# Two attention layers, a GCN layer and a GIN layer over a graph

A Trainium2 kernel in raw Bass, and a series of changes to it. Each change is traced through the code, then its result is given.

The kernel splits 206250 edges into 403 groups of 512 and 6250 nodes into 49 windows of 128, and each layer walks 451 steps that pair a group with a window. The sync engine loads edge arrays, features and parameters and stores the node tables; GPSIMD gathers table rows for each group into the eight-slot ring `rows` and scatter-adds first-pass rows into the DRAM tables `sums`. The vector engine builds one-hot matrices and scores, the tensor engine transposes and multiplies them into the eight PSUM banks, and the scalar engine applies activations and copies out of PSUM. Most step buffers have two halves chosen by step parity. The engines are ordered by explicit semaphores, and in the loops the targets are computed from the step, batch or ring count.

## The inputs

The reference program's inputs, by name, type and shape:

~~~text
x: float32 [6250, 64]
src: int32 [206250]
dst: int32 [206250]
edge_attr_64: float32 [206250, 64]
edge_attr_8: float32 [206250, 8]
edge_weight: float32 [206250]
L1_gnn_W1: float32 [64, 64]
L1_gnn_a1_src: float32 [64]
L1_gnn_a1_dst: float32 [64]
L1_gnn_b1: float32 [64]
L1_gnn_W2: float32 [64, 64]
L1_gnn_a2_src: float32 [64]
L1_gnn_a2_dst: float32 [64]
L1_gnn_b2: float32 [64]
L2_gnn_weight: float32 [64, 64]
L2_gnn_bias: float32 [64]
L3_gnn_W1: float32 [64, 64]
L3_gnn_b1: float32 [64]
L3_gnn_W2: float32 [64, 64]
L3_gnn_b2: float32 [64]
~~~

## The kernel

This version passes the check below. Parts that the changes do not touch are left out, as marked.

~~~python
from contextlib import ExitStack
import concourse.bass as bass
import numpy as np
from concourse import mybir
NODES, EDGES, DIM = 6250, 206250, 64
def graph_chain(nc, x, src, dst, edge_attr, edge_weight, weights, out):
    f32, i32 = mybir.dt.float32, mybir.dt.int32
    ALU = mybir.AluOpType
    ACT = mybir.ActivationFunctionType
    AX = mybir.AxisListType
    P = 128
    G = 4
    GROUP = P * G
    GROUPS = -(-EDGES // GROUP)
    REPEATED = GROUPS * GROUP - EDGES
    WINDOWS = -(-NODES // P)
    LAST_ROWS = NODES - (WINDOWS - 1) * P
    STEPS = GROUPS + WINDOWS - 1
    CUTS = WINDOWS - 1
    PADDED = WINDOWS * P
    TAB = 512
    RING = 8
    NOWHERE = -20000.0
    SUMS = 8
    SUM_ROWS = PADDED + P
    SLOPE, EPS = 0.2, 1e-5
    BATCH = 7
    C = DIM + 2
    (w_g1, as1, ad1, b_g1, w_g2, as2, ad2, b_g2, w_gcn, b_gcn, w_i1, b_i1, w_i2, b_i2) = weights
    sums = [nc.dram_tensor(f"sums{t}", [SUM_ROWS, DIM + 1], f32).ap() for t in range(SUMS)]
    table1 = nc.dram_tensor("table1", [PADDED, C], f32).ap()
    table2 = nc.dram_tensor("table2", [PADDED, C], f32).ap()
    table3 = nc.dram_tensor("table3", [PADDED, DIM], f32).ap()
    table4 = nc.dram_tensor("table4", [PADDED, DIM], f32).ap()
    sorted_edges = nc.dram_tensor("sorted_edges", [EDGES, 4], i32).ap()
    sorted_attr = nc.dram_tensor("sorted_attr", [EDGES, DIM], f32).ap()
    with ExitStack() as ctx:
        def sb(name, shape, dt=f32):
            return ctx.enter_context(nc.sbuf_tensor(name, shape, dt))[tuple([slice(None)] * len(shape))]
        def sem(name):
            return ctx.enter_context(nc.semaphore(name))
# ... lines 42 to 48 left out
        V = sb("V", [P, WINDOWS, DIM])
# ... lines 50 to 93 left out
        idx_ring = sb("idx_ring", [P, 2, 4 * G], i32)
        stageT = sb("stageT", [DIM, BATCH * P])
        stage = sb("stage", [P, BATCH, DIM])
        local = sb("local", [P, STEPS, G])
        local_noself = sb("local_noself", [P, STEPS, G])
        src_col = sb("src_col", [P, 2, G])
        wgt_col = sb("wgt_col", [P, 2, G])
        weighed = sb("weighed", [P, G * P])
        sum_msg = sb("sum_msg", [P, 2, G * DIM])
        scratch = rows[:, :, :].rearrange("p r f -> p (r f)")
        iota_tab = sb("iota_tab", [P, TAB])
        big_zero = sb("big_zero", [P, SUM_ROWS // P * (DIM + 1)])
        banks = [ctx.enter_context(nc.psum_tensor(f"bank{i}", [P, 512], f32)) for i in range(8)]
        edges_in = sem("edges_in")
        x_in = sem("x_in")
        weight_in = sem("weight_in")
        params = sem("params")
        cleared = sem("cleared")
        counted = sem("counted")
        totals = sem("totals")
        stepped = sem("stepped")
        step_rows = sem("step_rows")
        tables_up = sem("tables_up")
        x_up = sem("x_up")
        ident_up = sem("ident_up")
# ... lines 119 to 121 left out
        w_up = sem("w_up")
        summed_in = sem("summed_in")
        least = {p: sem(f"{p}_least") for p in ("gat1", "gat2")}
        least_row = {p: sem(f"{p}_least_row") for p in ("gat1", "gat2")}
        least_one = {p: sem(f"{p}_least_one") for p in ("gat1", "gat2")}
        least_all = {p: sem(f"{p}_least_all") for p in ("gat1", "gat2")}
        spread = sem("spread")
        rooted = sem("rooted")
        pool_turn = sem("pool_turn")
        pe_turn = sem("pe_turn")
        sp_turn = sem("sp_turn")
        out_ready = sem("out_ready")
        consts = sem("consts")
        chain = sem("chain")
        act_chain = sem("act_chain")
        pe_chain = sem("pe_chain")
        stored = sem("stored")
        zeroed = sem("zeroed")
        sum_in = [sem(f"sum_in{i}") for i in range(2)]
        out_done = sem("out_done")
        block = ctx.enter_context(nc.Block())
        def need(engine, semaphore, value):
            if not isinstance(value, int) or value > 0:
                engine.wait_ge(semaphore, value)
        def walk(engine, step):
            step(0, 0, 0)
            step(1, 1, 0)
            with engine.Fori(1, (STEPS - 1) // 2) as i:
                for s in range(2):
                    step(2 * i + s, s, i)
            step(STEPS - 1, 0, (STEPS - 1) // 2)
        def entry(engine, k, field, top_value):
            return engine.value_load(steps_i[0:1, bass.ds(k, 1), field:field + 1], min_val=0, max_val=top_value)
        def window_of(engine, k):
            return entry(engine, k, 0, WINDOWS - 1)
        def slot_of(engine, k):
            return entry(engine, k, 2, RING - 1)
        by_g = lambda ap, n: ap.rearrange("p (g n) -> p g n", g=G)
        STAGES = ("gat1", "gat2", "gcn", "gin1", "gin2")
        PASSES = ("gat1", "gat2", "gcn", "gin")
# ... lines 162 to 177 left out
        att = {n: sem(f"att_{n}") for n in (
            "oh", "masked", "source", "turned", "turned_max", "ohT", "top_step", "score", "leaky", "pair",
            "drop", "top", "factor", "picked", "escore", "eleaky", "ediff", "eclamp", "prob", "scaled",
            "summed", "acc")}
        plain = {n: sem(f"plain_{n}") for n in ("oh", "summed", "acc", "added", "msg")}
        walked = {"gat1": 0, "gat2": STEPS, "gcn": 0, "gin": STEPS}
        staged_before = {s: i * (WINDOWS // BATCH) for i, s in enumerate(STAGES)}
        before = {p: i for i, p in enumerate(PASSES)}
        slot_uses = [len(range(r, GROUPS, RING)) for r in range(RING)]
        used = {"gat1": att["scaled"], "gat2": att["scaled"], "gcn": plain["summed"], "gin": plain["added"]}
        used_before = {"gat1": 0, "gat2": STEPS, "gcn": 0, "gin": 0}
        dst_groups = lambda a: a[0:(GROUPS - 1) * GROUP].rearrange("(e p g) -> p e g", p=P, g=G)
        last_group = lambda a: a[EDGES - GROUP:EDGES].rearrange("(p g) -> p g", g=G)
        @block.sync
        def _(sp):
            def load_edges(tile, source, semaphore):
                sp.dma_start(tile[:, 0:GROUPS - 1, :], dst_groups(source)).then_inc(semaphore, 16)
                sp.dma_start(tile[:, GROUPS - 1, :], last_group(source)).then_inc(semaphore, 16)
            load_edges(dst_i, dst, edges_in)
            load_edges(src_i, src, edges_in)
            sp.wait_ge(cleared, 3)
            sp.dma_start(V[:, 0:WINDOWS - 1, :], x[0:(WINDOWS - 1) * P, :].rearrange("(n p) f -> p n f", p=P)).then_inc(x_in, 16)
            sp.dma_start(V[0:LAST_ROWS, WINDOWS - 1, :], x[(WINDOWS - 1) * P:NODES, :]).then_inc(x_in, 16)
            load_edges(wgt, edge_weight, weight_in)
            for t in range(SUMS):
                sp.dma_start(sums[t].rearrange("(p a) f -> p (a f)", p=P), big_zero).then_inc(zeroed, 16)
            for j, b in enumerate((b_g1, b_g2, b_gcn, b_i1, b_i2)):
                sp.dma_start(bias_rows[:, j, :], b.rearrange("(o f) -> o f", o=1).broadcast_to([P, DIM])).then_inc(params, 16)
            for j, w in enumerate((w_g1, w_g2, w_gcn, w_i1, w_i2)):
                sp.dma_start(wmat[:, j, 0:DIM], w).then_inc(params, 16)
            for j, a in enumerate((as1, ad1, as2, ad2)):
                sp.dma_start(wsmall[:, j:j + 1], a.rearrange("(f o) -> f o", o=1)).then_inc(params, 16)
            for s in range(2):
                sp.wait_ge(added[s], 64 * (STEPS // 2 + (1 - s) * (STEPS % 2)))
            for t in range(SUMS):
                if t >= 2:
                    sp.wait_ge(summed_in, t - 1)
                buffer = (big, acc)[t % 2]
                sp.dma_start(buffer[:, :, 0:DIM + 1], sums[t][0:PADDED, :].rearrange("(n p) f -> p n f", p=P)).then_inc(sum_in[t % 2], 16)
            def ring(p, table, source, width):
                sp.wait_ge(table_ready[p], 1)
                sp.dma_start(table.rearrange("(n p) f -> p n f", p=P), source).then_inc(table_stored[p], 16)
                def numbers(i, b):
                    sp.dma_start(idx_ring[:, b, :], src_i[:, bass.ds(RING * i + 4 * b, 4), :].rearrange("p e g -> p (e g)")).then_inc(idx_in[b], 16)
                def report(turn, r):
                    sp.wait_ge(gathered[r], 64 * (turn + 1 + before[p] * slot_uses[r]))
                    if p == "gin":
                        sp.sem_inc(sp_turn, 1)
                        sp.wait_ge(attr_in[r], 16 * (turn + 1))
                    sp.sem_inc(rows_ready[p], 1)
                def edge_rows(i, r, last=False):
                    rows_of = edge_attr[EDGES - GROUP:EDGES, :] if last else edge_attr[bass.ds((RING * i + r) * GROUP, GROUP), :]
                    sp.dma_start(attr[:, r, :], rows_of.rearrange("(p g) f -> p (g f)", g=G)).then_inc(attr_in[r], 16)
                def take(i, r, first, tail=False, last=False):
                    if not first:
                        until = sp.value_load(freed_i[0:1, bass.ds(RING * i + r - RING, 1)], min_val=1, max_val=STEPS)
                        sp.wait_ge(used[p], until + used_before[p])
                        sp.sem_inc(slots_free, 1)
                    if p == "gin":
                        edge_rows(i, r, last)
# ... lines 238 to 259 left out
            ring("gin", table4, V[:, :, :], DIM)
            sp.wait_ge(out_ready, 1)
            sp.dma_start(out[0:(WINDOWS - 1) * P, :].rearrange("(n p) f -> p n f", p=P), V[:, 0:WINDOWS - 1, :]).then_inc(out_done, 16)
            sp.dma_start(out[(WINDOWS - 1) * P:NODES, :], V[0:LAST_ROWS, WINDOWS - 1, :]).then_inc(out_done, 16)
            sp.wait_ge(out_done, 32)
        @block.gpsimd
        def _(pool):
            def iota(tile, pattern, base, per_partition):
                nc.gpsimd.iota(tile, pattern=pattern, base=base, channel_multiplier=per_partition,
                               allow_small_or_imprecise_dtypes=True).then_inc(consts, 1)
            iota(iota_row[:], [[1, P]], 0, 0)
            iota(iota_col[:], [[1, 1]], 0, 1)
            iota(rev_row[:], [[-1, P]], P, 0)
            iota(rev_col[:], [[1, 1]], P, -1)
            iota(spare_row[:], [[1, 1]], PADDED, 1)
            iota(edge_no[:], [[1, G]], 0, G)
            iota(step_no[:], [[P, 4]], 0, 1)
            iota(cut_no[:], [[1, CUTS]], 0, 0)
            iota(iota_tab, [[1, TAB]], 0, 0)
            pool.wait_ge(zeroed, 16 * SUMS)
            def add_rows(k, s, i):
                pool.wait_ge(w0["idx"], k + 1)
                pool.wait_ge(w0["row"], k + 1)
                pool.sem_inc(pool_turn, 1)
                for g in range(G):
                    nc.gpsimd.indirect_dma_start(
                        out=sums[s * G + g], out_offset=bass.IndirectOffsetOnAxis(ap=idx[:, s, g:g + 1], axis=0),
                        in_=by_g(merged[:, s, :], DIM + 1)[:, g, :], in_offset=None,
                        compute_op=ALU.add).then_inc(added[s], 16)
            walk(pool, add_rows)
            def gather(p, table, width):
                pool.wait_ge(table_stored[p], 16)
                def batch(i, b, first, groups=4):
                    pool.wait_ge(idx_in[b], 16 * (i + 1 + before[p] * slot_uses[4 * b]))
                    for j in range(groups):
                        r = 4 * b + j
                        if not first:
                            pool.wait_ge(slots_free, RING * i + (r - RING + 1 + before[p] * (GROUPS - RING)))
                            pool.sem_inc(pool_turn, 1)
                        elif j == 0:
                            pool.sem_inc(pool_turn, 1)
                        for g in range(G):
                            nc.gpsimd.indirect_dma_start(
                                out=rows[:, r, g * width:(g + 1) * width], out_offset=None, in_=table,
                                in_offset=bass.IndirectOffsetOnAxis(ap=idx_ring[:, b, j * G + g:j * G + g + 1], axis=0),
                            ).then_inc(gathered[r], 16)
                batch(0, 0, True)
                batch(0, 1, True)
                full = GROUPS // RING
                with pool.Fori(1, full) as i:
                    batch(i, 0, False)
                    batch(i, 1, False)
                batch(full, 0, False, GROUPS - full * RING)
            gather("gat1", table1, C)
            gather("gat2", table2, C)
            gather("gcn", table3, DIM)
            gather("gin", table4, DIM)
        def node_loop(engine, body):
            body(0)
            with engine.Fori(1, WINDOWS // BATCH) as i:
                body(i)
        @block.tensor
        def _(pe):
            def transpose4(bank, tile, semaphore):
                for g in range(G):
                    last = nc.tensor.transpose(bank[:, g * P:(g + 1) * P], tile(g), ident[:])
                last.then_inc(semaphore, 1)
            pe.wait_ge(counted, CUTS)
            pe.wait_ge(ident_up, 1)
# ... lines 329 to 346 left out
            def turn0(k, s):
                need(pe, w0["ohT"], k - 1)
                pe.wait_ge(w0["oh"], k + 1)
                transpose4(banks[s], lambda g: oh[:, s, g * P:(g + 1) * P], w0["turned"])
                need(pe, w0["same"], k - 1)
                pe.wait_ge(w0["src_col"], k + 1)
                transpose4(banks[2 + s], lambda g: src_col[:, s, g:g + 1].broadcast_to([P, P]), w0["src_rows"])
            def step0(k, s, i):
# ... lines 355 to 369 left out
                last.then_inc(w0["merged"], 1)
            turn0(0, 0)
            walk(pe, step0)
            def node_stage(stage_name, j, cols, after):
                pe.wait_ge(*after)
                def body(i):
                    i = i + staged_before[stage_name]
                    need(pe, turned_sb, i)
                    pe.wait_ge(staged, i + 1)
                    pe.sem_inc(pe_turn, 1)
                    for b in range(BATCH):
                        last = nc.tensor.transpose(banks[b // 4][0:DIM, b % 4 * P:(b % 4 + 1) * P], stage[:, b, :], ident[:])
                    last.then_inc(turned, 1)
                    need(pe, collected, i)
                    pe.wait_ge(turned_sb, i + 1)
                    for b in range(BATCH):
                        last = nc.tensor.matmul(banks[2][:, b * cols:(b + 1) * cols], stageT[:, b * P:(b + 1) * P],
                                                wmat[:, j, 0:cols], start=True, stop=True)
                    last.then_inc(multiplied, 1)
                node_loop(pe, body)
            def attention(p, j, after):
# ... lines 391 to 397 left out
                def turn_oh(k, s):
                    K = k + walked[p]
                    need(pe, a["ohT"], K - 1)
                    pe.wait_ge(a["oh"], K + 1)
                    transpose4(banks[s], lambda g: oh[:, s, g * P:(g + 1) * P], a["turned"])
                def turn_masked(k, s):
                    K = k + walked[p]
                    need(pe, a["top_step"], K - 1)
                    pe.wait_ge(a["masked"], K + 1)
                    transpose4(banks[2 + s], lambda g: masked[:, s, g * P:(g + 1) * P], a["turned_max"])
                def step(k, s, i):
                    K = k + walked[p]
                    need(pe, a["eclamp"], K - 1)
                    pe.wait_ge(a["ohT"], K + 1)
                    pe.wait_ge(a["pair"], K + 1)
                    for g in range(G):
                        last = nc.tensor.matmul(banks[4 + s][:, 2 * g:2 * g + 2], ohT[:, s, g * P:(g + 1) * P], pair[:, s, :], start=True, stop=True)
# ... lines 415 to 427 left out
            def plain_walk(p):
                a = plain
                def step(k, s, i):
                    K = k + walked[p]
                    need(pe, a["acc"], K - 1)
                    pe.wait_ge(a["oh"], K + 1)
                    if p == "gcn":
                        slot = slot_of(pe, k)
                        pe.wait_ge(rows_ready[p], entry(pe, k, 3, GROUPS))
                    else:
                        pe.wait_ge(a["msg"], k + 1)
# ... lines 439 to 451 left out
        def _(act):
            def to_sbuf(k, s, a, reader):
                need(act, reader, k - 1)
                act.wait_ge(a["turned"], k + 1)
                nc.scalar.copy(ohT[:, s, :], banks[s][:, :]).then_inc(a["ohT"], 1)
            def step0(k, s, i):
                need(act, w0["merged"], k - 1)
                act.wait_ge(w0["weight"], k + 1)
                act.wait_ge(w0["picked"], k + 1)
                picked = by_g(banks[4 + s][:, 0:G * (DIM + 1)], DIM)
                out_rows = by_g(msg[:, s, :], DIM)
                for g in range(G):
                    nc.scalar.activation(out_rows[:, g, 0:DIM], picked[:, g, 0:DIM], ACT.Copy, scale=wgt_col[:, s, g:g + 1])
                nc.scalar.copy(out_rows[:, :, DIM], picked[:, :, DIM]).then_inc(w0["msg"], 1)
                if not (isinstance(k, int) and k == STEPS - 1):
                    to_sbuf(k + 1, 1 - s, w0, w0["picked"])
                need(act, added[s], 64 * i)
                act.wait_ge(w0["merged"], k + 1)
                nc.scalar.copy(merged[:, s, :], banks[6 + s][:, 0:G * (DIM + 1)]).then_inc(w0["row"], 1)
            to_sbuf(0, 0, w0, w0["picked"])
            walk(act, step0)
            def node_stage(stage_name):
                def body(i):
                    i = i + staged_before[stage_name]
                    need(act, multiplied, i)
                    act.wait_ge(turned, i + 1)
                    nc.scalar.copy(stageT[:, 0:4 * P], banks[0][0:DIM, :])
                    nc.scalar.copy(stageT[:, 4 * P:BATCH * P], banks[1][0:DIM, 0:(BATCH - 4) * P]).then_inc(turned_sb, 1)
                node_loop(act, body)
            def root(n, out_col, in_col, bias):
                act.wait_ge(spread, n)
                nc.scalar.activation(out_col, in_col, ACT.Sqrt, bias=bias).then_inc(rooted, 1)
            def attention(p):
                a = att
                node_stage(p)
                def step(k, s, i):
                    K = k + walked[p]
# ... lines 489 to 491 left out
                    act.wait_ge(a["eclamp"], K + 1)
                    nc.scalar.activation(edge4[:, s, 5, :], edge4[:, s, 4, :], ACT.Exp).then_inc(a["prob"], 1)
                    slot = slot_of(act, k)
                    need(act, a["summed"], K - 1)
# ... lines 496 to 505 left out
            def relu_walk():
                a, p = plain, "gin"
                def step(k, s, i):
                    K = k + walked[p]
                    need(act, a["summed"], K - 1)
                    act.wait_ge(a["added"], k + 1)
                    nc.scalar.activation(msg[:, s, 0:G * DIM], sum_msg[:, s, :], ACT.Relu).then_inc(a["msg"], 1)
                walk(act, step)
# ... lines 514 to 524 left out
        @block.vector
        def _(dve):
            counts = {}
            def link(instruction, semaphore=chain):
                counts[semaphore.name] = counts.get(semaphore.name, 0) + 1
                instruction.then_inc(semaphore, 1)
                dve.wait_ge(semaphore, counts[semaphore.name])
            tt, ts, stt, copy = nc.vector.tensor_tensor, nc.vector.tensor_scalar, nc.vector.scalar_tensor_tensor, nc.vector.tensor_copy
            reduce = nc.vector.tensor_reduce
            def move(out_tile, in_tile):
                return ts(out_tile, in_tile, 1.0, None, ALU.mult)
            def over(column, n, width):
                return column.unsqueeze(2).broadcast_to([P, n, width])
            link(nc.vector.memset(V[:], 0.0), cleared)
            link(nc.vector.memset(src_i[:, GROUPS, :], 0), cleared)
            link(nc.vector.memset(big_zero[:], 0.0), cleared)
            link(nc.vector.memset(ones[:], 1.0))
            link(nc.vector.memset(eps_col[:], EPS))
            link(nc.vector.memset(one_col[:], 1.0))
            link(nc.vector.memset(image[:], 1.0))
            dve.wait_ge(consts, 9)
            link(ts(ident[:], iota_row[:], iota_col[:], None, ALU.is_equal), ident_up)
            dve.wait_ge(edges_in, 64)
            link(copy(dst_f[:], dst_i[:]))
            link(ts(col[:, 0:G], edge_no[:], float(REPEATED), NOWHERE, ALU.is_lt, ALU.mult))
            link(tt(dst_f[:, GROUPS - 1, :], dst_f[:, GROUPS - 1, :], col[:, 0:G], ALU.add))
            flat = lambda t: t.rearrange("p e g -> p (e g)")
            link(tt(scratch[:, 0:GROUPS * G], flat(src_i[:, 0:GROUPS, :]), flat(dst_i[:]), ALU.is_equal))
            link(stt(flat(dst_noself[:]), scratch[:, 0:GROUPS * G], NOWHERE, flat(dst_f[:]), ALU.mult, ALU.add))
            for b in range(CUTS):
                link(ts(scratch[:, 0:GROUPS * G], flat(dst_f[:]), float(P * (b + 1)), None, ALU.is_lt, ALU.add,
                        accum_out=cuts[:, 0, b:b + 1]), counted)
            dve.wait_ge(totals, 1)
            link(ts(cuts_i[:], banks[0][:, 0:CUTS], float(-REPEATED), None, ALU.add))
            link(ts(cuts_i2[:], cuts_i[:], GROUP.bit_length() - 1, None, ALU.arith_shift_right))
            link(ts(cuts[:, 1, :], cuts_i2[:], float(GROUPS - 1), None, ALU.min))
            link(tt(cuts[:, 2, :], cuts[:, 1, :], cut_no[:], ALU.add))
            steps4 = over(step_no[:], 4, CUTS)
# ... lines 563 to 567 left out
            dve.wait_ge(step_rows, 1)
            link(copy(steps_i[:, :, 0], banks[1][:]))
            link(ts(win_base[:], banks[1][:], float(P), None, ALU.mult))
            link(tt(steps_i[:, :, 1], iota_tab[:], banks[1][:], ALU.subtract))
            link(ts(steps_i[:, :, 3], steps_i[:, :, 1], 1.0, None, ALU.add))
            link(ts(steps_i[:, :, 2], steps_i[:, :, 1], RING - 1, None, ALU.bitwise_and))
            link(tt(scratch[:, 0:TAB], iota_tab[:], banks[2][:], ALU.add))
            link(ts(freed_i[:], scratch[:, 0:TAB], 1.0, None, ALU.add), tables_up)
            dve.wait_ge(w_turned, 1)
            link(copy(wT[:].rearrange("p a b -> p (a b)"), banks[3][0:DIM, 0:2 * DIM]), wT_up)
            dve.wait_ge(w_scored, 1)
            link(copy(wmat[:, 0:2, DIM:C], banks[4][0:DIM, 0:4].rearrange("p (a b) -> p a b", a=2)), w_up)
            dve.wait_ge(x_in, 32)
            dve.wait_ge(weight_in, 32)
            link(copy(xaug[:, :, 0:DIM], V[:]), x_up)
            iota4 = iota_row[:].unsqueeze(1).broadcast_to([P, G, P])
            rev4 = rev_row[:].unsqueeze(1).broadcast_to([P, G, P])
            def ahead0(k, s):
                e = entry(dve, k, 1, GROUPS - 1)
                at = lambda t: t[:, bass.ds(e, 1), :].rearrange("p o g -> p (o g)")
                base = win_base[:, bass.ds(k, 1)]
                to = lambda t: t[:, bass.ds(k, 1), :].rearrange("p o g -> p (o g)")
                ts(to(local), at(dst_f), base, None, ALU.subtract).then_inc(w0["local"], 1)
                ts(to(local_noself), at(dst_noself), base, None, ALU.subtract).then_inc(w0["local_noself"], 1)
                need(dve, w0["src_rows"], k - 1)
                need(dve, w0["idx"], k - 1)
                move(src_col[:, s, :], at(src_i)).then_inc(w0["src_col"], 1)
                need(dve, w0["msg"], k - 1)
                move(wgt_col[:, s, :], at(wgt)).then_inc(w0["weight"], 1)
                need(dve, w0["turned"], k - 1)
                dve.wait_ge(w0["local"], k + 1)
                tt(by_g(oh[:, s, :], P), iota4, over(to(local), G, P), ALU.is_equal).then_inc(w0["oh"], 1)
            def step0(k, s, i):
                if not (isinstance(k, int) and k == STEPS - 1):
                    ahead0(k + 1, 1 - s)
                need(dve, w0["merged"], k - 1)
                dve.wait_ge(w0["src_rows"], k + 1)
                dve.wait_ge(w0["src_col"], k + 1)
                tt(by_g(masked[:, s, :], P), by_g(banks[2 + s][:, :], P), over(src_col[:, s, :], G, P), ALU.is_equal).then_inc(w0["same"], 1)
                dve.wait_ge(w0["same"], k + 1)
                need(dve, w0["first"], k)
                tt(by_g(weighed[:], P), by_g(masked[:, s, :], P), rev4, ALU.mult).then_inc(w0["weighed"], 1)
                dve.wait_ge(w0["weighed"], k + 1)
                reduce(edge4[:, s, 0, :], by_g(weighed[:], P), AX.X, ALU.max).then_inc(w0["first"], 1)
                dve.wait_ge(w0["first"], k + 1)
                ts(edge4[:, s, 1, :], edge4[:, s, 0, :], rev_col[:], None, ALU.is_equal).then_inc(w0["keep"], 1)
                dve.wait_ge(w0["keep"], k + 1)
                stt(edge4[:, s, 2, :], src_col[:, s, :], spare_row[:], edge4[:, s, 1, :], ALU.subtract, ALU.mult).then_inc(w0["at"], 1)
                need(dve, added[s], 64 * i)
                dve.wait_ge(w0["at"], k + 1)
                ts(idx[:, s, :], edge4[:, s, 2, :], spare_row[:], None, ALU.add).then_inc(w0["idx"], 1)
            ahead0(0, 0)
            walk(dve, step0)
# ... lines 621 to 626 left out
            def wait_root(instruction):
                link(instruction, spread)
                roots[0] += 1
                dve.wait_ge(rooted, roots[0])
# ... lines 631 to 634 left out
            def layer_norm(final=False):
                sq = big[:, :, 0:DIM]
                link(reduce(stat[:, 0, :], V[:], AX.X, ALU.add))
                link(ts(stat[:, 0, :], stat[:, 0, :], 1.0 / DIM, None, ALU.mult))
                link(tt(V[:], V[:], over(stat[:, 0, :], WINDOWS, DIM), ALU.subtract))
                link(tt(sq, V[:], V[:], ALU.mult))
                link(reduce(stat[:, 0, :], sq, AX.X, ALU.add))
                wait_root(ts(stat[:, 0, :], stat[:, 0, :], 1.0 / DIM, None, ALU.mult))
                link(nc.vector.reciprocal(stat[:, 0, :], stat[:, 1, :]))
                if final:
                    link(tt(V[:], V[:], over(stat[:, 0, :], WINDOWS, DIM), ALU.mult), out_ready)
                else:
                    link(tt(V[:], V[:], over(stat[:, 0, :], WINDOWS, DIM), ALU.mult))
                    link(copy(resid[:], V[:]))
            def add_bias(j):
                link(tt(V[:], V[:], bias_rows[:, j:j + 1, :].broadcast_to([P, WINDOWS, DIM]), ALU.add))
            def node_stage(name, cols, target):
                base = staged_before[name]
                def body(i):
                    need(dve, turned, i + base)
                    move(stage[:], V[:, bass.ds(BATCH * i, BATCH), :]).then_inc(staged, 1)
                    dve.wait_ge(multiplied, i + base + 1)
                    move(target[:, bass.ds(BATCH * i, BATCH), 0:cols],
                         banks[2][:, 0:BATCH * cols].rearrange("p (b c) -> p b c", b=BATCH)).then_inc(collected, 1)
                node_loop(dve, body)
                dve.wait_ge(collected, base + WINDOWS // BATCH)
            def attention(p, bias):
                a = att
                node_stage(p, C, image)
                link(copy(score_d[:], image[:, :, DIM + 1]))
                link(copy(stat[:, 0, :], image[:, :, DIM]))
                link(nc.vector.memset(image[:, :, DIM:DIM + 1], 1.0))
                link(reduce(col[:, 0:1], stat[:, 0, :], AX.X, ALU.min), least[p])
                dve.wait_ge(least_row[p], 1)
                link(reduce(col[0:1, 1:2], banks[3][0:1, 0:P], AX.X, ALU.min), least_one[p])
                dve.wait_ge(least_all[p], 1)
                link(ts(col[:, 2:3], banks[4][:, 0:1], -1.0, None, ALU.add))
                link(ts(score_d[:], score_d[:], col[:, 2:3], None, ALU.add))
                link(ts(image[:, :, DIM + 1], stat[:, 0, :], col[:, 2:3], None, ALU.subtract), table_ready[p])
                link(copy(acc[:], image[:]))
                link(tt(stat[:, 0, :], image[:, :, DIM + 1], score_d[:], ALU.add))
                link(stt(top[:], stat[:, 0, :], SLOPE, stat[:, 0, :], ALU.mult, ALU.max))
                rows_at = lambda slot: rows[:, bass.ds(slot, 1), :].rearrange("p o (g c) -> p (o g) c", g=G)
                def ahead_oh(k, s):
                    K = k + walked[p]
                    need(dve, a["summed"], K - 1)
                    tt(by_g(oh[:, s, :], P), iota4, over(local_noself[:, bass.ds(k, 1), :].rearrange("p o g -> p (o g)"), G, P),
                       ALU.is_equal).then_inc(a["oh"], 1)
                def ahead_masked(k, s):
                    K = k + walked[p]
                    slot = slot_of(dve, k)
                    dve.wait_ge(rows_ready[p], entry(dve, k, 3, GROUPS))
                    need(dve, a["escore"], K - 1)
                    move(edge4[:, s, 0, :], rows_at(slot)[:, :, DIM + 1]).then_inc(a["source"], 1)
                    need(dve, a["turned_max"], K - 1)
                    dve.wait_ge(a["oh"], K + 1)
                    dve.wait_ge(a["source"], K + 1)
                    tt(by_g(masked[:, s, :], P), by_g(oh[:, s, :], P), over(edge4[:, s, 0, :], G, P), ALU.mult).then_inc(a["masked"], 1)
                def collect(k, s):
                    K = k + walked[p]
                    n = window_of(dve, k)
                    dve.wait_ge(a["factor"], K + 1)
                    dve.wait_ge(a["summed"], K + 1)
                    need(dve, a["acc"], K)
                    here = acc[:, bass.ds(n, 1), 0:DIM + 1].rearrange("p o c -> p (o c)")
                    stt(here, here, node1[:, s, 4:5], banks[6 + s][:, 0:DIM + 1], ALU.mult, ALU.add).then_inc(a["acc"], 1)
                def step(k, s, i):
                    K = k + walked[p]
                    n = window_of(dve, k)
                    of_node = lambda t: t[:, bass.ds(n, 1)]
                    dve.wait_ge(a["turned_max"], K + 1)
                    reduce(node1[:, s, 0:1], banks[2 + s][:, :], AX.X, ALU.max).then_inc(a["top_step"], 1)
                    need(dve, a["picked"], K - 1)
                    move(pair[:, s, 0:1], of_node(score_d))
                    dve.wait_ge(a["top_step"], K + 1)
                    tt(node1[:, s, 1:2], node1[:, s, 0:1], of_node(score_d), ALU.add).then_inc(a["score"], 1)
                    dve.wait_ge(a["score"], K + 1)
                    stt(node1[:, s, 2:3], node1[:, s, 1:2], SLOPE, node1[:, s, 1:2], ALU.mult, ALU.max).then_inc(a["leaky"], 1)
                    dve.wait_ge(a["leaky"], K + 1)
                    need(dve, a["top"], K)
                    tt(pair[:, s, 1:2], of_node(top), node1[:, s, 2:3], ALU.max).then_inc(a["pair"], 1)
                    dve.wait_ge(a["pair"], K + 1)
                    need(dve, a["factor"], K - 1)
                    tt(node1[:, s, 3:4], of_node(top), pair[:, s, 1:2], ALU.subtract).then_inc(a["drop"], 1)
                    dve.wait_ge(a["drop"], K + 1)
                    move(of_node(top), pair[:, s, 1:2]).then_inc(a["top"], 1)
                    if not (isinstance(k, int) and k == 0):
                        collect(k - 1, 1 - s)
                    more = not (isinstance(k, int) and k == STEPS - 1)
                    if more:
                        ahead_oh(k + 1, 1 - s)
                    picked = banks[4 + s][:, 0:2 * G].rearrange("p (g c) -> p g c", g=G)
                    dve.wait_ge(a["picked"], K + 1)
                    tt(edge4[:, s, 1, :], edge4[:, s, 0, :], picked[:, :, 0], ALU.add).then_inc(a["escore"], 1)
                    dve.wait_ge(a["escore"], K + 1)
                    stt(edge4[:, s, 2, :], edge4[:, s, 1, :], SLOPE, edge4[:, s, 1, :], ALU.mult, ALU.max).then_inc(a["eleaky"], 1)
                    dve.wait_ge(a["eleaky"], K + 1)
                    tt(edge4[:, s, 3, :], edge4[:, s, 2, :], picked[:, :, 1], ALU.subtract).then_inc(a["ediff"], 1)
                    dve.wait_ge(a["ediff"], K + 1)
                    need(dve, a["prob"], K - 1)
                    ts(edge4[:, s, 4, :], edge4[:, s, 3, :], 60.0, None, ALU.min).then_inc(a["eclamp"], 1)
                    if more:
                        ahead_masked(k + 1, 1 - s)
# ... lines 738 to 747 left out
            def plain_walk(p):
                a = plain
                def ahead(k, s):
                    K = k + walked[p]
                    need(dve, a["summed"], K - 1)
                    tt(by_g(oh[:, s, :], P), iota4, over(local[:, bass.ds(k, 1), :].rearrange("p o g -> p (o g)"), G, P),
                       ALU.is_equal).then_inc(a["oh"], 1)
                    if p == "gin":
                        slot = slot_of(dve, k)
                        dve.wait_ge(rows_ready[p], entry(dve, k, 3, GROUPS))
                        need(dve, a["msg"], k - 1)
                        at = lambda t: t[:, bass.ds(slot, 1), 0:G * DIM].rearrange("p o f -> p (o f)")
                        tt(sum_msg[:, s, :], at(rows), at(attr), ALU.add).then_inc(a["added"], 1)
                def step(k, s, i):
                    K = k + walked[p]
                    if not (isinstance(k, int) and k == STEPS - 1):
                        ahead(k + 1, 1 - s)
                    n = window_of(dve, k)
                    need(dve, a["acc"], K)
                    dve.wait_ge(a["summed"], K + 1)
                    here = acc[:, bass.ds(n, 1), 0:DIM].rearrange("p o c -> p (o c)")
                    tt(here, here, banks[6 + s][:, 0:DIM], ALU.add).then_inc(a["acc"], 1)
# ... lines 770 to 796 left out
_INS = ["x", "src", "dst", "edge_attr_64", "edge_weight",
# ... lines 798 to 800 left out
def kernel(**inputs):
# ... lines 802 to 807 left out
    for name in _INS:
        a = _np.ascontiguousarray(inputs[name])
        arrays[f"in_{name}"] = a
        args.append(nc.dram_tensor(f"in_{name}", a.shape, _mybir.dt.from_np(a.dtype), kind="ExternalInput").ap())
    out = nc.dram_tensor("out_0", (NODES, DIM), _mybir.dt.float32, kind="ExternalOutput").ap()
# ... lines 813 to 816 left out
~~~

## The check

Each version is built for the chip and then run in the instruction-level simulator with its race detector on. The run must end, and the outputs must be finite and agree with the reference within bounds. A version can fail by a data race (a PSUM bank conflict among them), a semaphore race, a deadlock, NaN or inf, wrong values, a read of memory that it has not written, or a refusal by the build. The simulator fills memory that was never written with NaN and refuses most reads of bytes that still belong to an earlier tile.

## Change 1, to the kernel above

~~~diff
--- before.py
+++ after.py
@@ -591,9 +591,9 @@
                 ts(to(local_noself), at(dst_noself), base, None, ALU.subtract).then_inc(w0["local_noself"], 1)
                 need(dve, w0["src_rows"], k - 1)
                 need(dve, w0["idx"], k - 1)
-                move(src_col[:, s, :], at(src_i)).then_inc(w0["src_col"], 1)
+                copy(src_col[:, s, :], at(src_i)).then_inc(w0["src_col"], 1)
                 need(dve, w0["msg"], k - 1)
-                move(wgt_col[:, s, :], at(wgt)).then_inc(w0["weight"], 1)
+                copy(wgt_col[:, s, :], at(wgt)).then_inc(w0["weight"], 1)
                 need(dve, w0["turned"], k - 1)
                 dve.wait_ge(w0["local"], k + 1)
                 tt(by_g(oh[:, s, :], P), iota4, over(to(local), G, P), ALU.is_equal).then_inc(w0["oh"], 1)
@@ -652,9 +652,9 @@
                 base = staged_before[name]
                 def body(i):
                     need(dve, turned, i + base)
-                    move(stage[:], V[:, bass.ds(BATCH * i, BATCH), :]).then_inc(staged, 1)
+                    copy(stage[:], V[:, bass.ds(BATCH * i, BATCH), :]).then_inc(staged, 1)
                     dve.wait_ge(multiplied, i + base + 1)
-                    move(target[:, bass.ds(BATCH * i, BATCH), 0:cols],
+                    copy(target[:, bass.ds(BATCH * i, BATCH), 0:cols],
                          banks[2][:, 0:BATCH * cols].rearrange("p (b c) -> p b c", b=BATCH)).then_inc(collected, 1)
                 node_loop(dve, body)
                 dve.wait_ge(collected, base + WINDOWS // BATCH)
~~~

The change replaces `move` with `copy` for `src_col` and `wgt_col` in `ahead0`, and for `stage` and `target` in `node_stage`. Two things are to be checked: whether `copy` converts the int32 values of `src_i` to the same f32 numbers in `src_col`, and whether the existing waits still order each read and reuse of `stage` and `banks[2]` around the copies.

`src_i` holds int32 node numbers below `NODES` = 6250, and `src_col` and `wgt_col` are declared with the default f32. The vector engine converts integer operands to fp32, exactly below 2^24, and `link(copy(dst_f[:], dst_i[:]))` already makes that conversion for the other end of each edge. So `copy` leaves the same numbers in `src_col`.

`WINDOWS` is 49, so a stage has seven batches. Before rewriting `stage` the vector engine waits for `turned` at `i + base`; the tensor engine adds one on its seventh transpose, so every earlier batch has been read. The transposes wait on `staged`, which the copy itself increments.

Seven matmuls fill at most 7 × 66 = 462 of the 512 columns of `banks[2]`, and the last increments `multiplied`. Matmuls complete in program order, so `dve.wait_ge(multiplied, i + base + 1)` covers all seven. The copy out increments `collected`, and `need(pe, collected, i)` holds the next batch's matmuls until it has finished. Every increment keeps its place, so each read and reuse stays ordered.

Verdict: it passes the check.

Result: the version passed the check.

## Change 2, on top of change 1

~~~diff
--- before.py
+++ after.py
@@ -104,9 +104,7 @@
         iota_tab = sb("iota_tab", [P, TAB])
         big_zero = sb("big_zero", [P, SUM_ROWS // P * (DIM + 1)])
         banks = [ctx.enter_context(nc.psum_tensor(f"bank{i}", [P, 512], f32)) for i in range(8)]
-        edges_in = sem("edges_in")
-        x_in = sem("x_in")
-        weight_in = sem("weight_in")
+        loaded = sem("loaded")
         params = sem("params")
         cleared = sem("cleared")
         counted = sem("counted")
@@ -128,8 +126,6 @@
         spread = sem("spread")
         rooted = sem("rooted")
         pool_turn = sem("pool_turn")
-        pe_turn = sem("pe_turn")
-        sp_turn = sem("sp_turn")
         out_ready = sem("out_ready")
         consts = sem("consts")
         chain = sem("chain")
@@ -190,15 +186,15 @@
         last_group = lambda a: a[EDGES - GROUP:EDGES].rearrange("(p g) -> p g", g=G)
         @block.sync
         def _(sp):
-            def load_edges(tile, source, semaphore):
-                sp.dma_start(tile[:, 0:GROUPS - 1, :], dst_groups(source)).then_inc(semaphore, 16)
-                sp.dma_start(tile[:, GROUPS - 1, :], last_group(source)).then_inc(semaphore, 16)
-            load_edges(dst_i, dst, edges_in)
-            load_edges(src_i, src, edges_in)
+            def load_edges(tile, source):
+                sp.dma_start(tile[:, 0:GROUPS - 1, :], dst_groups(source)).then_inc(loaded, 16)
+                sp.dma_start(tile[:, GROUPS - 1, :], last_group(source)).then_inc(loaded, 16)
+            load_edges(dst_i, dst)
+            load_edges(src_i, src)
             sp.wait_ge(cleared, 3)
-            sp.dma_start(V[:, 0:WINDOWS - 1, :], x[0:(WINDOWS - 1) * P, :].rearrange("(n p) f -> p n f", p=P)).then_inc(x_in, 16)
-            sp.dma_start(V[0:LAST_ROWS, WINDOWS - 1, :], x[(WINDOWS - 1) * P:NODES, :]).then_inc(x_in, 16)
-            load_edges(wgt, edge_weight, weight_in)
+            sp.dma_start(V[:, 0:WINDOWS - 1, :], x[0:(WINDOWS - 1) * P, :].rearrange("(n p) f -> p n f", p=P)).then_inc(loaded, 16)
+            sp.dma_start(V[0:LAST_ROWS, WINDOWS - 1, :], x[(WINDOWS - 1) * P:NODES, :]).then_inc(loaded, 16)
+            load_edges(wgt, edge_weight)
             for t in range(SUMS):
                 sp.dma_start(sums[t].rearrange("(p a) f -> p (a f)", p=P), big_zero).then_inc(zeroed, 16)
             for j, b in enumerate((b_g1, b_g2, b_gcn, b_i1, b_i2)):
@@ -222,7 +218,6 @@
                 def report(turn, r):
                     sp.wait_ge(gathered[r], 64 * (turn + 1 + before[p] * slot_uses[r]))
                     if p == "gin":
-                        sp.sem_inc(sp_turn, 1)
                         sp.wait_ge(attr_in[r], 16 * (turn + 1))
                     sp.sem_inc(rows_ready[p], 1)
                 def edge_rows(i, r, last=False):
@@ -376,7 +371,6 @@
                     i = i + staged_before[stage_name]
                     need(pe, turned_sb, i)
                     pe.wait_ge(staged, i + 1)
-                    pe.sem_inc(pe_turn, 1)
                     for b in range(BATCH):
                         last = nc.tensor.transpose(banks[b // 4][0:DIM, b % 4 * P:(b % 4 + 1) * P], stage[:, b, :], ident[:])
                     last.then_inc(turned, 1)
@@ -531,8 +525,6 @@
                 dve.wait_ge(semaphore, counts[semaphore.name])
             tt, ts, stt, copy = nc.vector.tensor_tensor, nc.vector.tensor_scalar, nc.vector.scalar_tensor_tensor, nc.vector.tensor_copy
             reduce = nc.vector.tensor_reduce
-            def move(out_tile, in_tile):
-                return ts(out_tile, in_tile, 1.0, None, ALU.mult)
             def over(column, n, width):
                 return column.unsqueeze(2).broadcast_to([P, n, width])
             link(nc.vector.memset(V[:], 0.0), cleared)
@@ -544,7 +536,7 @@
             link(nc.vector.memset(image[:], 1.0))
             dve.wait_ge(consts, 9)
             link(ts(ident[:], iota_row[:], iota_col[:], None, ALU.is_equal), ident_up)
-            dve.wait_ge(edges_in, 64)
+            dve.wait_ge(loaded, 64)
             link(copy(dst_f[:], dst_i[:]))
             link(ts(col[:, 0:G], edge_no[:], float(REPEATED), NOWHERE, ALU.is_lt, ALU.mult))
             link(tt(dst_f[:, GROUPS - 1, :], dst_f[:, GROUPS - 1, :], col[:, 0:G], ALU.add))
@@ -577,8 +569,7 @@
             link(copy(wT[:].rearrange("p a b -> p (a b)"), banks[3][0:DIM, 0:2 * DIM]), wT_up)
             dve.wait_ge(w_scored, 1)
             link(copy(wmat[:, 0:2, DIM:C], banks[4][0:DIM, 0:4].rearrange("p (a b) -> p a b", a=2)), w_up)
-            dve.wait_ge(x_in, 32)
-            dve.wait_ge(weight_in, 32)
+            dve.wait_ge(loaded, 128)
             link(copy(xaug[:, :, 0:DIM], V[:]), x_up)
             iota4 = iota_row[:].unsqueeze(1).broadcast_to([P, G, P])
             rev4 = rev_row[:].unsqueeze(1).broadcast_to([P, G, P])
@@ -685,7 +676,7 @@
                     slot = slot_of(dve, k)
                     dve.wait_ge(rows_ready[p], entry(dve, k, 3, GROUPS))
                     need(dve, a["escore"], K - 1)
-                    move(edge4[:, s, 0, :], rows_at(slot)[:, :, DIM + 1]).then_inc(a["source"], 1)
+                    copy(edge4[:, s, 0, :], rows_at(slot)[:, :, DIM + 1]).then_inc(a["source"], 1)
                     need(dve, a["turned_max"], K - 1)
                     dve.wait_ge(a["oh"], K + 1)
                     dve.wait_ge(a["source"], K + 1)
@@ -705,7 +696,7 @@
                     dve.wait_ge(a["turned_max"], K + 1)
                     reduce(node1[:, s, 0:1], banks[2 + s][:, :], AX.X, ALU.max).then_inc(a["top_step"], 1)
                     need(dve, a["picked"], K - 1)
-                    move(pair[:, s, 0:1], of_node(score_d))
+                    copy(pair[:, s, 0:1], of_node(score_d))
                     dve.wait_ge(a["top_step"], K + 1)
                     tt(node1[:, s, 1:2], node1[:, s, 0:1], of_node(score_d), ALU.add).then_inc(a["score"], 1)
                     dve.wait_ge(a["score"], K + 1)
@@ -717,7 +708,7 @@
                     need(dve, a["factor"], K - 1)
                     tt(node1[:, s, 3:4], of_node(top), pair[:, s, 1:2], ALU.subtract).then_inc(a["drop"], 1)
                     dve.wait_ge(a["drop"], K + 1)
-                    move(of_node(top), pair[:, s, 1:2]).then_inc(a["top"], 1)
+                    copy(of_node(top), pair[:, s, 1:2]).then_inc(a["top"], 1)
                     if not (isinstance(k, int) and k == 0):
                         collect(k - 1, 1 - s)
                     more = not (isinstance(k, int) and k == STEPS - 1)
~~~

The change merges `edges_in`, `x_in` and `weight_in` into `loaded`, removes `pe_turn` and `sp_turn` with their increments, and replaces the remaining `move` calls with `copy`. Two things are to be checked: whether the adjacent waits left in `report` and `node_stage` still build and hold back what follows them, and whether `loaded` at 64 implies that every load of `dst_i` and `src_i` has landed.

In `report` the sync engine now meets `sp.wait_ge(gathered[r], ...)` and `sp.wait_ge(attr_in[r], 16 * (turn + 1))` back to back, and `sp.sem_inc(rows_ready[p], 1)` follows both in its stream. In `node_stage` the tensor engine meets the waits on `turned_sb` and `staged` and then the transposes. `turn0` already stacks two waits on that engine in the same way, and the sync engine already meets its two waits on `added` back to back, so these places still hold back what follows.

`loaded` receives eight increments of 16: two each for `dst_i`, `src_i`, `V` and `wgt`. Only `sp.wait_ge(cleared, 3)` separates the first four DMAs from the last four. `cleared` reaches 3 from three vector memsets, which depend on no load.

All eight transfers can therefore be in flight when the vector engine stands at `dve.wait_ge(loaded, 64)`. DMA completion does not follow issue order, and the `V` and `wgt` transfers alone bring 4 × 16 = 64. The wait can pass with `dst_i` and `src_i` not landed, and `link(copy(dst_f[:], dst_i[:]))` then reads unfinished data, on a chip as well.

Verdict: it fails with a semaphore race.

Result: the version failed with a semaphore race.

~~~text
SemaphoreRace: DVE (I-4372) waits for semaphore $100 loaded >= 64, which can be met by SP (I-52) (incremented it to 16), SP (I-53) (incremented it to 32), SP (I-54) (incremented it to 48), SP (I-55) (incremented it to 64) and also by SP (I-57) (incremented it to 80), SP (I-58) (incremented it to 96), SP (I-59) (incremented it to 112), SP (I-60) (incremented it to 128): on hardware the wait may pass after either.
~~~

## Change 3, to the kernel above

~~~diff
--- before.py
+++ after.py
@@ -104,9 +104,7 @@
         iota_tab = sb("iota_tab", [P, TAB])
         big_zero = sb("big_zero", [P, SUM_ROWS // P * (DIM + 1)])
         banks = [ctx.enter_context(nc.psum_tensor(f"bank{i}", [P, 512], f32)) for i in range(8)]
-        edges_in = sem("edges_in")
-        x_in = sem("x_in")
-        weight_in = sem("weight_in")
+        loaded = sem("loaded")
         params = sem("params")
         cleared = sem("cleared")
         counted = sem("counted")
@@ -190,15 +188,15 @@
         last_group = lambda a: a[EDGES - GROUP:EDGES].rearrange("(p g) -> p g", g=G)
         @block.sync
         def _(sp):
-            def load_edges(tile, source, semaphore):
-                sp.dma_start(tile[:, 0:GROUPS - 1, :], dst_groups(source)).then_inc(semaphore, 16)
-                sp.dma_start(tile[:, GROUPS - 1, :], last_group(source)).then_inc(semaphore, 16)
-            load_edges(dst_i, dst, edges_in)
-            load_edges(src_i, src, edges_in)
+            def load_edges(tile, source):
+                sp.dma_start(tile[:, 0:GROUPS - 1, :], dst_groups(source)).then_inc(loaded, 16)
+                sp.dma_start(tile[:, GROUPS - 1, :], last_group(source)).then_inc(loaded, 16)
+            load_edges(dst_i, dst)
+            load_edges(src_i, src)
             sp.wait_ge(cleared, 3)
-            sp.dma_start(V[:, 0:WINDOWS - 1, :], x[0:(WINDOWS - 1) * P, :].rearrange("(n p) f -> p n f", p=P)).then_inc(x_in, 16)
-            sp.dma_start(V[0:LAST_ROWS, WINDOWS - 1, :], x[(WINDOWS - 1) * P:NODES, :]).then_inc(x_in, 16)
-            load_edges(wgt, edge_weight, weight_in)
+            sp.dma_start(V[:, 0:WINDOWS - 1, :], x[0:(WINDOWS - 1) * P, :].rearrange("(n p) f -> p n f", p=P)).then_inc(loaded, 16)
+            sp.dma_start(V[0:LAST_ROWS, WINDOWS - 1, :], x[(WINDOWS - 1) * P:NODES, :]).then_inc(loaded, 16)
+            load_edges(wgt, edge_weight)
             for t in range(SUMS):
                 sp.dma_start(sums[t].rearrange("(p a) f -> p (a f)", p=P), big_zero).then_inc(zeroed, 16)
             for j, b in enumerate((b_g1, b_g2, b_gcn, b_i1, b_i2)):
@@ -544,7 +542,7 @@
             link(nc.vector.memset(image[:], 1.0))
             dve.wait_ge(consts, 9)
             link(ts(ident[:], iota_row[:], iota_col[:], None, ALU.is_equal), ident_up)
-            dve.wait_ge(edges_in, 64)
+            dve.wait_ge(loaded, 64)
             link(copy(dst_f[:], dst_i[:]))
             link(ts(col[:, 0:G], edge_no[:], float(REPEATED), NOWHERE, ALU.is_lt, ALU.mult))
             link(tt(dst_f[:, GROUPS - 1, :], dst_f[:, GROUPS - 1, :], col[:, 0:G], ALU.add))
@@ -577,8 +575,7 @@
             link(copy(wT[:].rearrange("p a b -> p (a b)"), banks[3][0:DIM, 0:2 * DIM]), wT_up)
             dve.wait_ge(w_scored, 1)
             link(copy(wmat[:, 0:2, DIM:C], banks[4][0:DIM, 0:4].rearrange("p (a b) -> p a b", a=2)), w_up)
-            dve.wait_ge(x_in, 32)
-            dve.wait_ge(weight_in, 32)
+            dve.wait_ge(loaded, 128)
             link(copy(xaug[:, :, 0:DIM], V[:]), x_up)
             iota4 = iota_row[:].unsqueeze(1).broadcast_to([P, G, P])
             rev4 = rev_row[:].unsqueeze(1).broadcast_to([P, G, P])
~~~

The change replaces `edges_in`, `x_in` and `weight_in` with one semaphore, `loaded`, on which the vector engine waits for 64 and later for 128. Two things are to be checked: whether `loaded` at 64 implies that the four DMAs into `dst_i` and `src_i` have landed, and whether `loaded` at 128 implies that `V` and `wgt` are complete before their first reads.

The sync engine issues two DMAs into `dst_i` and two into `src_i`, passes `sp.wait_ge(cleared, 3)`, then issues two into `V` and two into `wgt`. All eight add 16 to `loaded`. The three increments of `cleared` come from the vector engine's memsets of `V`, the tail of `src_i` and `big_zero`, which stand ahead of `dve.wait_ge(loaded, 64)` and wait for no edge data.

So the later four DMAs can run while the earlier four are unfinished. The Trainium skill, page "DMA: Bandwidth & Descriptors", states that a later DMA's increments can fill the count that an earlier one was meant to supply. Here `V` and `wgt` give 4 × 16 = 64, the whole target. The wait can pass with `dst_i` not fully landed, and the next line, `link(copy(dst_f[:], dst_i[:]))`, reads it; `src_i` is read shortly after.

The later wait for 128 equals the full total of 8 × 16, so `V` and `wgt` are complete there. The fault lies at 64, and it would be real on a chip.

Verdict: it fails with a semaphore race.

Result: the version failed with a semaphore race.

~~~text
SemaphoreRace: DVE (I-4401) waits for semaphore $100 loaded >= 64, which can be met by SP (I-52) (incremented it to 16), SP (I-53) (incremented it to 32), SP (I-54) (incremented it to 48), SP (I-55) (incremented it to 64) and also by SP (I-57) (incremented it to 80), SP (I-58) (incremented it to 96), SP (I-59) (incremented it to 112), SP (I-60) (incremented it to 128): on hardware the wait may pass after either.
~~~
